# A change to a kernel

A Trainium2 kernel in Tile. Each change is traced through the code before it is run; then its result is given, and at the end why.

## The inputs

From the reference program:

~~~python
kernel_name = 'mk_adj_resnorm_d2_adj_512_70ba11'
def setup_inputs(seed: int = 0):
    np.random.seed(seed)
    _w = jnp.asarray
    def _rec_inputs():
        import jax
        import jax.numpy as jnp
        _gk = jax.random.key(seed)
        x = -0.0005207 + 1.001 * jax.random.normal(jax.random.fold_in(_gk, 1), (64, 256, 512), jnp.float32)
        _a = jax.random.bernoulli(jax.random.fold_in(_gk, 2), 0.0625, (64, 256, 256))
        _a = jnp.logical_or(_a, jnp.eye(256, dtype=bool))
        _af = _a.astype(jnp.float32)
        adj = _af
        _nm = jnp.ones((64, 256), dtype=bool)
        nodemask = _nm
        return x, adj, nodemask
    x, adj, nodemask = _rec_inputs()
    def _L0_gnn_setup():
        import jax, jax.numpy as jnp
        import numpy as np
        N = 4096
        F_IN = 512
        UNITS = 64
        HEADS = 8
        NEG_BIG = -10000000000.0
        key = jax.random.key(seed)
        ks = jax.random.split(key, 7)
        X = jax.random.normal(ks[0], (1, N, F_IN), dtype=jnp.float32)
        A = (jax.random.uniform(ks[1], (1, N, N)) < 0.008).astype(jnp.float32)
        A = jnp.maximum(A, jnp.eye(N, dtype=jnp.float32)[None])
        glorot = lambda k, shp: jax.random.uniform(k, shp, jnp.float32, -1.0, 1.0) * jnp.sqrt(6.0 / (shp[-2] + shp[-1]))
        W = glorot(ks[2], (HEADS, F_IN, UNITS))
        b = jnp.zeros((HEADS, UNITS), dtype=jnp.float32)
        a_self = glorot(ks[3], (HEADS, UNITS, 1))[..., 0]
        a_neigh = glorot(ks[4], (HEADS, UNITS, 1))[..., 0]
        return {'X': X, 'A': A, 'W': W, 'b': b, 'a_self': a_self, 'a_neigh': a_neigh}
    _L0_gnn_all = _L0_gnn_setup()
    _L0_gnn_in = {k: v for k, v in _L0_gnn_all.items() if k in ('W', 'b', 'a_self', 'a_neigh', )}
    del _L0_gnn_all
    def _L1_gnn_setup():
        import jax, jax.numpy as jnp
        import numpy as np
        HEADS = 8
        DIM_HEAD = 64
        LA = 0.33
        LD = 0.33
        LG = 0.33
        key = jax.random.key(seed)
        ks = jax.random.split(key, 6)
        B, N, D = (4, 1024, 512)
        inner = HEADS * DIM_HEAD
        x = jax.random.normal(ks[0], (B, N, D), jnp.float32)
        mask = jax.random.uniform(ks[1], (B, N)) < 0.9
        adjacency_mat = (jax.random.uniform(ks[2], (B, N, N)) < 0.05).astype(jnp.float32)
        distance_mat = jax.random.uniform(ks[3], (B, N, N), jnp.float32) * 5.0
        W_qkv = jax.random.normal(ks[4], (D, inner * 3), jnp.float32) * 0.02
        W_out = jax.random.normal(ks[5], (inner, D), jnp.float32) * 0.02
        b_out = jnp.zeros((D,), jnp.float32)
        return {'x': x, 'mask': mask, 'adjacency_mat': adjacency_mat, 'distance_mat': distance_mat, 'W_qkv': W_qkv, 'W_out': W_out, 'b_out': b_out}
    _L1_gnn_all = _L1_gnn_setup()
    _L1_gnn_in = {k: v for k, v in _L1_gnn_all.items() if k in ('W_qkv', 'W_out', 'b_out', )}
    del _L1_gnn_all
    return {
        "x": x,
        "adj": adj,
        "nodemask": nodemask,
        "L0_gnn_W": _L0_gnn_in["W"],
        "L0_gnn_b": _L0_gnn_in["b"],
        "L0_gnn_a_self": _L0_gnn_in["a_self"],
        "L0_gnn_a_neigh": _L0_gnn_in["a_neigh"],
        "L1_gnn_W_qkv": _L1_gnn_in["W_qkv"],
        "L1_gnn_W_out": _L1_gnn_in["W_out"],
        "L1_gnn_b_out": _L1_gnn_in["b_out"],
    }
~~~

## The kernel

This version passes the check below.

~~~python
from contextlib import ExitStack
import concourse.bass as bass
import concourse.tile as tile
from concourse import mybir
from concourse.masks import make_identity
from concourse._compat import with_exitstack
FT = mybir.dt.float32
U8 = mybir.dt.uint8
AF = mybir.ActivationFunctionType
ALU = mybir.AluOpType
AX = mybir.AxisListType
@with_exitstack
def kernel_body(
    ctx: ExitStack,
    tc: tile.TileContext,
    x: bass.AP,
    adj: bass.AP,
    nodemask: bass.AP,
    w0: bass.AP,
    b0: bass.AP,
    a_self: bass.AP,
    a_neigh: bass.AP,
    w_qkv: bass.AP,
    w_out: bass.AP,
    b_out: bass.AP,
    out: bass.AP,
):
    nc = tc.nc
    P = 128
    NB, N, F = x.shape
    H, _, U = w0.shape
    T = N // P
    C = F // P
    HG = H // 2
    UA = U + 1
    NEG = 1e10
    HIDE = 2.0**100
    TINY = 1e-30
    LA = 0.33
    L_BOTH = 0.33
    EPS = 1e-5
    consts = ctx.enter_context(tc.tile_pool(name="consts", bufs=1))
    io = ctx.enter_context(tc.tile_pool(name="io", bufs=3))
    work = ctx.enter_context(tc.tile_pool(name="work", bufs=2))
    small = ctx.enter_context(tc.tile_pool(name="small", bufs=4))
    dram = ctx.enter_context(
        tc.tile_pool(name="dram", bufs=3, space=bass.MemoryType.DRAM)
    )
    psum = ctx.enter_context(
        tc.tile_pool(name="psum", bufs=2, space=bass.MemoryType.PSUM)
    )
    def ps_tile(shape, name):
        return psum.tile(shape, FT, tag="mm", name=name, bufs=4)
    matmul = nc.tensor.matmul
    def transpose(dst, src):
        nc.tensor.transpose(dst, src, ident[: src.shape[0], : src.shape[0]])
    traced, last = set(), {}
    def in_order():
        new = []
        for ins in reversed(nc.cur_bb.bb.instructions):
            if ins.name in traced:
                break
            traced.add(ins.name)
            new.append(ins)
        for ins in reversed(new):
            if ins.engine == mybir.EngineType.SP:
                continue
            if ins.engine in last:
                tc.add_manual_dep(
                    ins,
                    last[ins.engine],
                    mybir.DependencyInfo(
                        mybir.DependencyClass.NoSync, mybir.DependencyReason.DATA
                    ),
                    reason="order of the source",
                )
            last[ins.engine] = ins.name
    X, ADJ, MROW = {}, {}, {}
    def load(b):
        X[b] = io.tile([P, T, F], FT, tag="x", name=f"x_{b}", bufs=3)
        nc.sync.dma_start(X[b], x[b].rearrange("(t p) f -> p t f", p=P))
        ADJ[b] = io.tile([P, T, N], FT, tag="adj", name=f"adj_{b}", bufs=3)
        nc.sync.dma_start(ADJ[b], adj[b].rearrange("(t p) n -> p t n", p=P))
        MROW[b] = io.tile([P, N], U8, tag="mask", name=f"mask_{b}", bufs=4)
        nc.sync.dma_start(MROW[b], nodemask[b].partition_broadcast(P))
    load(0)
    w0_sb = consts.tile([P, C, H, U], FT, name="w0_sb")
    for c in range(C):
        nc.sync.dma_start(
            w0_sb[:, c], w0[:, c * P : (c + 1) * P, :].rearrange("h p u -> p h u")
        )
    mask_sb = io.tile([NB, N], U8, tag="mask", name="mask_sb", bufs=4)
    nc.sync.dma_start(mask_sb, nodemask)
    b0_bc = consts.tile([P, F], FT, name="b0_bc")
    nc.scalar.dma_start(b0_bc, b0.rearrange("h u -> (h u)").partition_broadcast(P))
    bo_bc = consts.tile([P, F], FT, name="bo_bc")
    nc.scalar.dma_start(bo_bc, b_out.partition_broadcast(P))
    wqkv_sb = consts.tile([P, C, 3, H, U], FT, name="wqkv_sb")
    for c in range(C):
        for s in range(3):
            nc.scalar.dma_start(
                wqkv_sb[:, c, s],
                w_qkv[c * P : (c + 1) * P, :].rearrange(
                    "p (h s u) -> p s h u", s=3, u=U
                )[:, s],
            )
    wo_sb = consts.tile([P, C, F], FT, name="wo_sb")
    nc.scalar.dma_start(wo_sb, w_out.rearrange("(c p) f -> p c f", p=P))
    ident = consts.tile([P, P], FT, name="ident")
    make_identity(nc, ident)
    eps = consts.tile([P, 1], FT, name="eps")
    nc.vector.memset(eps, EPS)
    neg = consts.tile([P, 1], FT, name="neg")
    nc.vector.memset(neg, -NEG)
    ones = consts.tile([P, P // 4], FT, name="ones")
    nc.vector.memset(ones, 1.0 / LA)
    mhalf = consts.tile([P, T], FT, name="mhalf")
    nc.vector.memset(mhalf, -0.5)
    wa = consts.tile([P, C, 2, H], FT, name="wa")
    for s, a in enumerate((a_self, a_neigh)):
        a_bc = work.tile([P, H, U], FT, tag="oT", name=f"a_bc_{s}", bufs=1)
        nc.sync.dma_start(
            a_bc.rearrange("p h u -> p (h u)"),
            a.rearrange("h u -> (h u)").partition_broadcast(P),
        )
        for c in range(C):
            prod = work.tile([P, H, U], FT, tag="o", name=f"prod_{c}_{s}", bufs=1)
            nc.vector.tensor_mul(prod, w0_sb[:, c], a_bc)
            nc.vector.tensor_reduce(wa[:, c, s], prod, AX.X, ALU.add)
    for c in range(C):
        nc.vector.tensor_scalar_mul(wqkv_sb[:, c, 0], wqkv_sb[:, c, 0], U**-0.5)
    maskf = work.tile([NB, N], FT, tag="far", name="maskf", bufs=1)
    nc.vector.tensor_copy(maskf, mask_sb)
    pm = ps_tile([P, T, NB], "pm")
    for t in range(T):
        transpose(pm[:, t, :], maskf[:, t * P : (t + 1) * P])
    hide = consts.tile([P, T, NB], FT, name="hide")
    nc.vector.tensor_scalar(hide, pm, -1.0, HIDE, op0=ALU.add, op1=ALU.mult)
    m33 = consts.tile([P, T, NB], FT, name="m33")
    nc.vector.tensor_scalar_mul(m33, pm, L_BOTH)
    def transposed(src, dst, b, what):
        def one(t):
            pt = ps_tile([P, C, P], f"pt_{what}_{b}_{t}")
            for c in range(C):
                transpose(pt[:, c, :], src[:, t, c * P : (c + 1) * P])
            nc.scalar.copy(dst[:, :, t * P : (t + 1) * P], pt)
        return one
    def weighted(g, t, weights, v, b, what):
        av = ps_tile([P, HG, UA], f"av_{what}_{b}_{g}_{t}")
        for k in range(HG):
            h = g * HG + k
            for j in range(T):
                matmul(
                    av[:, k, :],
                    weights[h][:, j, t * P : (t + 1) * P],
                    v[:, j, h, :],
                    start=(j == 0),
                    stop=(j == T - 1),
                )
        return av
    def layernorm(dst, src, b, what):
        mv = small.tile([P, T, 2], FT, tag="mv", name=f"mv_{what}_{b}")
        for t in range(T):
            st = small.tile([P, 6], FT, tag="st", name=f"st_{what}_{b}_{t}")
            nc.vector.bn_stats(st, src[:, t, :])
            nc.vector.bn_aggr(mv[:, t, :], st)
        rstd = small.tile([P, T], FT, tag="rstd", name=f"rstd_{what}_{b}")
        nc.gpsimd.tensor_scalar_add(rstd, mv[:, :, 1], EPS)
        nc.gpsimd.tensor_tensor(rstd, rstd, mhalf, op=ALU.pow)
        shift = small.tile([P, T], FT, tag="shift", name=f"shift_{what}_{b}")
        nc.vector.scalar_tensor_tensor(
            shift, mv[:, :, 0], -1.0, rstd, op0=ALU.mult, op1=ALU.mult
        )
        for t in range(T):
            nc.scalar.activation(
                dst[:, t, :],
                src[:, t, :],
                AF.Identity,
                bias=shift[:, t : t + 1],
                scale=rstd[:, t : t + 1],
            )
    V0, GB, CCOL, AT, CT, MF = {}, {}, {}, {}, {}, {}
    def proj0(b):
        xT = work.tile([P, C, N], FT, tag="xT", name=f"xT_{b}")
        feat = work.tile([P, T, H, U], FT, tag="feat", name=f"feat_{b}", bufs=1)
        V0[b] = work.tile([P, T, H, UA], FT, tag="v0", name=f"v0_{b}")
        GB[b] = work.tile([P, H, N + 1], FT, tag="gb", name=f"gb_{b}", bufs=1)
        AT[b] = work.tile([P, T, N], FT, tag="at", name=f"at_{b}")
        CT[b] = work.tile([P, T, N], FT, tag="ct", name=f"ct_{b}", bufs=4)
        ecol = small.tile([P, T, 2, H], FT, tag="ecol", name=f"ecol_{b}", bufs=2)
        CCOL[b] = small.tile([P, T, H], FT, tag="ccol", name=f"ccol_{b}", bufs=2)
        wcol = small.tile([P, T, H], FT, tag="wcol", name=f"wcol_{b}", bufs=2)
        tr = transposed(X[b], xT, b, "x")
        def adjacency():
            pa = ps_tile([P, T, N], f"pa_{b}")
            for j in range(T):
                for t in range(T):
                    transpose(
                        pa[:, j, t * P : (t + 1) * P],
                        ADJ[b][:, t, j * P : (j + 1) * P],
                    )
            far = work.tile([P, T, N], FT, tag="far", name=f"far_{b}", bufs=1)
            nc.scalar.activation(far, pa, AF.Exp, scale=-1.0)
            nc.scalar.activation(AT[b], pa, AF.Exp, bias=neg, scale=NEG)
            nc.vector.tensor_add(CT[b], pa, far)
            mrow = MF[b] = small.tile([P, N], FT, tag="mf", name=f"mf_{b}", bufs=3)
            nc.gpsimd.tensor_copy(mrow, MROW[b])
            for j in range(T):
                nc.vector.scalar_tensor_tensor(
                    CT[b][:, j, :],
                    CT[b][:, j, :],
                    m33[:, j, b : b + 1],
                    mrow,
                    op0=ALU.mult,
                    op1=ALU.mult,
                )
            even = work.tile([P, N], FT, tag="far", name=f"even_{b}", bufs=1)
            nc.gpsimd.tensor_scalar(
                even, mrow, -LA / N, LA / N, op0=ALU.mult, op1=ALU.add
            )
            for j in range(T):
                nc.gpsimd.tensor_add(CT[b][:, j, :], CT[b][:, j, :], even)
        def logits():
            pe = ps_tile([P, T, 2 * H], f"pe_{b}")
            for t in range(T):
                for c in range(C):
                    matmul(
                        pe[:, t, :],
                        xT[:, c, t * P : (t + 1) * P],
                        wa[:, c].rearrange("p s h -> p (s h)"),
                        start=(c == 0),
                        stop=(c == C - 1),
                    )
            nc.vector.tensor_copy(ecol.rearrange("p t s h -> p t (s h)"), pe)
        def rows():
            pr = ps_tile([H, 2, N], f"pr_{b}")
            for s in range(2):
                for t in range(T):
                    transpose(pr[:, s, t * P : (t + 1) * P], ecol[:, t, s, :])
            grow = small.tile([H, N + 1], FT, tag="grow", name=f"grow_{b}", bufs=2)
            nb = small.tile([H, 1], FT, tag="nb", name=f"nb_{b}", bufs=2)
            nc.vector.tensor_reduce(grow[:, N : N + 1], pr[:, 1, :], AX.X, ALU.max)
            nc.vector.tensor_scalar_mul(nb, grow[:, N : N + 1], -0.8)
            nc.scalar.activation(
                grow[:, :N], pr[:, 0, :], AF.Exp, bias=nb, scale=-0.8
            )
            nc.vector.tensor_scalar(
                grow[:, :N], grow[:, :N], 1.0, TINY, op0=ALU.min, op1=ALU.max
            )
            gs = dram.tile([H, N + 1], FT, tag="gs", name=f"gs_{b}")
            nc.sync.dma_start(gs, grow)
            nc.sync.dma_start(
                GB[b].rearrange("p h n -> p (h n)"),
                gs.rearrange("h n -> (h n)").partition_broadcast(P),
            )
        def columns():
            nd = small.tile([P, T, H], FT, tag="nd", name=f"nd_{b}", bufs=2)
            nc.vector.tensor_sub(
                nd,
                ecol[:, :, 1, :],
                GB[b][:, :, N].unsqueeze(1).to_broadcast([P, T, H]),
            )
            nc.scalar.activation(CCOL[b], nd, AF.Exp, scale=0.8)
            nc.scalar.activation(wcol, nd, AF.Exp, scale=0.2)
        def features(t):
            pf = ps_tile([P, F], f"pf_{b}_{t}")
            for c in range(C):
                matmul(
                    pf,
                    xT[:, c, t * P : (t + 1) * P],
                    w0_sb[:, c].rearrange("p h u -> p (h u)"),
                    start=(c == 0),
                    stop=(c == C - 1),
                )
            nc.scalar.copy(feat[:, t].rearrange("p h u -> p (h u)"), pf)
        def scaled(t):
            nc.gpsimd.tensor_mul(
                V0[b][:, t, :, :U],
                feat[:, t],
                wcol[:, t, :].unsqueeze(2).to_broadcast([P, H, U]),
            )
            nc.gpsimd.tensor_copy(V0[b][:, t, :, U], wcol[:, t, :])
        return dict(
            xT=tr,
            logits=logits,
            rows=rows,
            columns=columns,
            adjacency=adjacency,
            features=features,
            scaled=scaled,
        )
    X1 = {}
    def attend0(b):
        o = work.tile([P, T, F], FT, tag="o", name=f"o0_{b}", bufs=1)
        X1[b] = io.tile([P, T, F], FT, tag="x1", name=f"x1_{b}", bufs=3)
        pT = {}
        def weights(h):
            pT[h] = work.tile([P, T, N], FT, tag="pT", name=f"pT_{b}_{h}", bufs=8)
            for j in range(T):
                nc.vector.scalar_tensor_tensor(
                    pT[h][:, j, :],
                    GB[b][:, h, :N],
                    CCOL[b][:, j, h : h + 1],
                    AT[b][:, j, :],
                    op0=ALU.max,
                    op1=ALU.mult,
                )
        def values(g, t):
            av = weighted(g, t, pT, V0[b], b, "h0")
            rec = small.tile([P, HG], FT, tag="rec", name=f"rec0_{b}_{g}_{t}")
            nc.vector.reciprocal(rec, av[:, :, U])
            s = slice(g * HG * U, (g + 1) * HG * U)
            nc.vector.tensor_mul(
                o[:, t, s].rearrange("p (h u) -> p h u", u=U),
                av[:, :, :U],
                rec.unsqueeze(2).to_broadcast([P, HG, U]),
            )
            nc.gpsimd.tensor_add(o[:, t, s], o[:, t, s], b0_bc[:, s])
        def end():
            for t in range(T):
                nc.vector.scalar_tensor_tensor(
                    o[:, t, :], o[:, t, :], 0.0, X[b][:, t, :], op0=ALU.max, op1=ALU.add
                )
            layernorm(X1[b], o, b, "l0")
            X.pop(b)
        return dict(weights=weights, values=values, end=end)
    QK, V1 = {}, {}
    def proj1(b):
        hT = work.tile([P, C, N], FT, tag="xT", name=f"hT_{b}")
        QK[b] = work.tile([P, HG, 2, N], FT, tag="qk", name=f"qk_{b}", bufs=1)
        V1[b] = work.tile([P, T, H, U], FT, tag="v1", name=f"v1_{b}")
        tr = transposed(X1[b], hT, b, "h")
        def qk(g):
            pq = ps_tile([P, 2, N], f"pq_{b}_{g}")
            for s in range(2):
                for c in range(C):
                    matmul(
                        pq[:, s, :],
                        wqkv_sb[:, c, s, 2 * g : 2 * g + 2, :].rearrange(
                            "p h u -> p (h u)"
                        ),
                        hT[:, c, :],
                        start=(c == 0),
                        stop=(c == C - 1),
                    )
            nc.scalar.copy(QK[b][:, g], pq)
        def values(t):
            pv = ps_tile([P, F], f"pv_{b}_{t}")
            for c in range(C):
                matmul(
                    pv,
                    hT[:, c, t * P : (t + 1) * P],
                    wqkv_sb[:, c, 2].rearrange("p h u -> p (h u)"),
                    start=(c == 0),
                    stop=(c == C - 1),
                )
            nc.scalar.copy(V1[b][:, t].rearrange("p h u -> p (h u)"), pv)
        return dict(hT=tr, qk=qk, values=values)
    PROBS, REC = {}, {}
    def softmax1(b):
        PROBS[b] = [
            work.tile([P, 2, T, N], FT, tag="p", name=f"p_{b}_{g}", bufs=6)
            for g in range(HG)
        ]
        REC[b] = work.tile([P, 4, 2, N], FT, tag="rb", name=f"rb_{b}", bufs=1)
        both = {}
        def scores(g):
            pz = psum.tile([P, 2, T, N], FT, tag="sc", name=f"pz_{b}_{g}", bufs=2)
            for j in range(T):
                for r in range(2):
                    rows = slice(r * U, (r + 1) * U)
                    matmul(
                        pz[:, r, j, :],
                        QK[b][rows, g, 1, j * P : (j + 1) * P],
                        QK[b][rows, g, 0, :],
                        start=True,
                        stop=True,
                    )
            p = PROBS[b][g]
            for j in range(T):
                nc.scalar.activation(
                    p[:, :, j, :], pz[:, :, j, :], AF.Exp, bias=hide[:, j, b : b + 1]
                )
            both[g] = work.tile([P, 2, N], FT, tag="both", name=f"both_{b}_{g}", bufs=3)
            nc.vector.scalar_tensor_tensor(
                both[g], p[:, :, 0, :], TINY, p[:, :, 1, :], op0=ALU.add, op1=ALU.add
            )
        def sums(pd, g):
            for r in range(2):
                k = 2 * (g % 2) + r
                matmul(
                    pd[k * 32 : (k + 1) * 32, g // 2, :],
                    ones,
                    both[g][:, r, :],
                    start=True,
                    stop=True,
                    tile_position=(0, 32 * k),
                )
        def reciprocals():
            pd = ps_tile([P, 2, N], f"pd_{b}")
            for g in range(HG):
                sums(pd, g)
            rec = work.tile([P, 2, N], FT, tag="rec1", name=f"rec1_{b}", bufs=1)
            nc.vector.reciprocal(rec, pd)
            nc.vector.tensor_mul(
                rec, rec, MF[b].unsqueeze(1).to_broadcast([P, 2, N])
            )
            rs = dram.tile([4, 2, N], FT, tag="rs", name=f"rs_{b}")
            nc.sync.dma_start(rs, rec[0:P:32])
            nc.sync.dma_start(
                REC[b].rearrange("p k g n -> p (k g n)"),
                rs.rearrange("k g n -> (k g n)").partition_broadcast(P),
            )
        return dict(scores=scores, reciprocals=reciprocals)
    def attend1(b):
        oT = work.tile([P, C, N], FT, tag="oT", name=f"oT_{b}", bufs=1)
        av = {}
        def weights(g):
            p = PROBS[b][g]
            for r in range(2):
                k = 2 * (g % 2) + r
                nc.gpsimd.tensor_mul(
                    p[:, r],
                    p[:, r],
                    REC[b][:, k, g // 2, :].unsqueeze(1).to_broadcast([P, T, N]),
                )
                nc.vector.tensor_add(p[:, r], p[:, r], CT[b])
        def values(g):
            if g % 2 == 0:
                av[0] = ps_tile([P, 2, N], f"av1_{b}_{g}")
            for j in range(T):
                for r in range(2):
                    matmul(
                        av[0][r * U : (r + 1) * U, g % 2, :],
                        V1[b][:, j, 2 * g + r, :],
                        PROBS[b][g][:, r, j, :],
                        start=(j == 0),
                        stop=(j == T - 1),
                    )
            if g % 2 == 1:
                nc.scalar.copy(oT[:, g - 1 : g + 1, :], av[0])
        def residual():
            for t in range(T):
                nc.gpsimd.tensor_add(X1[b][:, t, :], X1[b][:, t, :], bo_bc)
        def project(t):
            po = ps_tile([P, F], f"po_{b}_{t}")
            for c in range(C):
                matmul(
                    po,
                    oT[:, c, t * P : (t + 1) * P],
                    wo_sb[:, c, :],
                    start=(c == 0),
                    stop=(c == C - 1),
                )
            nc.vector.tensor_add(X1[b][:, t, :], po, X1[b][:, t, :])
        def end():
            layernorm(X1[b], X1[b], b, "l1")
            nc.sync.dma_start(out[b].rearrange("(t p) f -> p t f", p=P), X1[b])
        return dict(
            weights=weights, residual=residual, values=values, project=project, end=end
        )
    stages = dict(
        proj0=proj0, attend0=attend0, proj1=proj1, softmax1=softmax1, attend1=attend1
    )
    S = {}
    def do(stage, b, step, *args):
        if 0 <= b < NB:
            if (stage, b) not in S:
                S[stage, b] = stages[stage](b)
            S[stage, b][step](*args)
            in_order()
    def attention0_beside_projections1(b):
        do("proj1", b - 1, "qk", 0)
        do("attend0", b, "weights", 4)
        do("attend0", b, "weights", 5)
        do("attend1", b - 2, "weights", 0)
        do("proj1", b - 1, "qk", 1)
        do("attend0", b, "weights", 6)
        do("attend0", b, "weights", 7)
        do("attend0", b, "values", 0, 0)
        do("attend1", b - 2, "weights", 1)
        do("proj1", b - 1, "qk", 2)
        do("attend0", b, "values", 0, 1)
        do("attend1", b - 2, "weights", 2)
        do("proj1", b - 1, "qk", 3)
        do("attend0", b, "values", 1, 0)
        do("attend1", b - 2, "weights", 3)
        do("proj1", b - 1, "values", 0)
        do("attend0", b, "values", 1, 1)
        do("proj0", b + 1, "xT", 0)
        do("proj0", b + 1, "xT", 1)
        do("attend0", b, "end")
        do("attend1", b - 2, "residual")
        do("proj1", b - 1, "values", 1)
    def attention1_beside_projections0(b):
        for g in range(HG):
            do("attend1", b - 2, "values", g)
        do("softmax1", b - 1, "scores", 0)
        do("softmax1", b - 1, "scores", 1)
        do("proj0", b + 1, "logits")
        do("proj0", b + 1, "features", 0)
        do("softmax1", b - 1, "scores", 2)
        do("softmax1", b - 1, "scores", 3)
        do("proj0", b + 1, "rows")
        do("attend1", b - 2, "project", 0)
        do("proj0", b + 1, "adjacency")
        do("softmax1", b - 1, "reciprocals")
        do("proj0", b + 1, "features", 1)
        do("proj1", b, "hT", 0)
        do("proj1", b, "hT", 1)
        do("proj0", b + 1, "columns")
        for t in range(T):
            do("proj0", b + 1, "scaled", t)
        do("attend1", b - 2, "project", 1)
        do("attend1", b - 2, "end")
        for h in range(HG):
            do("attend0", b + 1, "weights", h)
    if NB > 1:
        load(1)
    for b in range(-1, NB + 2):
        if 0 <= b and b + 2 < NB:
            load(b + 2)
        attention0_beside_projections1(b)
        attention1_beside_projections0(b)
_INS = [
    "x",
    "adj",
    "nodemask",
    "L0_gnn_W",
    "L0_gnn_b",
    "L0_gnn_a_self",
    "L0_gnn_a_neigh",
    "L1_gnn_W_qkv",
    "L1_gnn_W_out",
    "L1_gnn_b_out",
]
def kernel(**inputs):
    import numpy as _np
    import concourse.bacc as _bacc
    import concourse.tile as _tile
    from concourse import mybir as _mybir
    from concourse.bass_utils import run_bass_kernel_spmd as _run
    nc = _bacc.Bacc("TRN2", target_bir_lowering=False, num_devices=1)
    arrays, args = {}, []
    for name in _INS:
        a = _np.ascontiguousarray(inputs[name])
        if a.dtype == _np.bool_:
            a = a.view(_np.uint8)
        arrays[f"in_{name}_dram"] = a
        args.append(
            nc.dram_tensor(
                f"in_{name}_dram",
                a.shape,
                _mybir.dt.from_np(a.dtype),
                kind="ExternalInput",
            ).ap()
        )
    args.append(
        nc.dram_tensor(
            "out_0_dram", inputs["x"].shape, _mybir.dt.float32, kind="ExternalOutput"
        ).ap()
    )
    with _tile.TileContext(nc) as tc:
        kernel_body(tc, *args)
    r = _run(nc, [arrays], core_ids=[0])
    return r.results[0]["out_0_dram"]
~~~

## The check

Each version is built for the chip and then run in the instruction-level simulator with its race detector on. The run must end, and the outputs must be finite and agree with the reference within bounds. A version can fail by a data race, a semaphore race, a deadlock, NaN or inf, wrong values, a read of memory that it has not written, or a refusal by the build. The simulator fills memory that was never written with NaN and refuses most reads of bytes that still belong to an earlier tile. Tile gives a tile its slot at its first write; tiles of one tag take their slots in the order in which the code first writes them, while other ready work may be reordered; a deadlock over slots is found when the kernel is built. The race detector takes semaphore waits and drains, with what follows from them, as order. Queue order serves between TensorE's matmuls and transposes, except in the row-tile case below; on another engine it does not order a compute instruction's write after an earlier compute instruction's read, whatever the distance. It also counts as data races, when nothing orders them, two engines on one PSUM bank and 32-partition quadrant, reads included; two matmuls from different row tiles of one tiling mode into one bank and quadrant; and two Pool instructions in which different Q7 cores both read or both write the same 16 partitions, the cores being counted from each operand's start partition. A wait on an engine's compute instruction covers its earlier compute instructions. Most reads of SBUF or PSUM bytes last written under another tensor's name are refused, padding included.

## Change 1, to the kernel above

~~~diff
--- before.py
+++ after.py
@@ -85,27 +85,46 @@
         nc.sync.dma_start(MROW[b], nodemask[b].partition_broadcast(P))
     load(0)
     w0_sb = consts.tile([P, C, H, U], FT, name="w0_sb")
+    a_bc = [
+        work.tile([P, H, U], FT, tag=tag, name=f"a_bc_{tag}", bufs=bufs)
+        for tag, bufs in (("oT", 1), ("p", 8))
+    ]
+    mask_sb = io.tile([NB, N], U8, tag="mask", name="mask_sb", bufs=4)
     for c in range(C):
         nc.sync.dma_start(
             w0_sb[:, c], w0[:, c * P : (c + 1) * P, :].rearrange("h p u -> p h u")
         )
-    mask_sb = io.tile([NB, N], U8, tag="mask", name="mask_sb", bufs=4)
-    nc.sync.dma_start(mask_sb, nodemask)
+        if c == 0:
+            nc.sync.dma_start(mask_sb, nodemask)
+            for a, dst in zip((a_self, a_neigh), a_bc):
+                nc.sync.dma_start(
+                    dst.rearrange("p h u -> p (h u)"),
+                    a.rearrange("h u -> (h u)").partition_broadcast(P),
+                )
     b0_bc = consts.tile([P, F], FT, name="b0_bc")
-    nc.scalar.dma_start(b0_bc, b0.rearrange("h u -> (h u)").partition_broadcast(P))
-    bo_bc = consts.tile([P, F], FT, name="bo_bc")
-    nc.scalar.dma_start(bo_bc, b_out.partition_broadcast(P))
+    nc.sync.dma_start(b0_bc, b0.rearrange("h u -> (h u)").partition_broadcast(P))
+    if NB > 1:
+        load(1)
     wqkv_sb = consts.tile([P, C, 3, H, U], FT, name="wqkv_sb")
-    for c in range(C):
-        for s in range(3):
-            nc.scalar.dma_start(
+    for s in range(3):
+        for c in range(C):
+            nc.sync.dma_start(
                 wqkv_sb[:, c, s],
                 w_qkv[c * P : (c + 1) * P, :].rearrange(
                     "p (h s u) -> p s h u", s=3, u=U
                 )[:, s],
             )
+    KG = P // (N // 16)
+    rowmask = consts.tile([P, NB, 16], U8, name="rowmask")
+    for k in range(KG):
+        nc.sync.dma_start(
+            rowmask[k * P // KG : (k + 1) * P // KG],
+            nodemask.rearrange("b (n c) -> n b c", c=16),
+        )
+    bo_bc = consts.tile([P, F], FT, name="bo_bc")
+    nc.sync.dma_start(bo_bc, b_out.partition_broadcast(P))
     wo_sb = consts.tile([P, C, F], FT, name="wo_sb")
-    nc.scalar.dma_start(wo_sb, w_out.rearrange("(c p) f -> p c f", p=P))
+    nc.sync.dma_start(wo_sb, w_out.rearrange("(c p) f -> p c f", p=P))
     ident = consts.tile([P, P], FT, name="ident")
     make_identity(nc, ident)
     eps = consts.tile([P, 1], FT, name="eps")
@@ -116,19 +135,6 @@
     nc.vector.memset(ones, 1.0 / LA)
     mhalf = consts.tile([P, T], FT, name="mhalf")
     nc.vector.memset(mhalf, -0.5)
-    wa = consts.tile([P, C, 2, H], FT, name="wa")
-    for s, a in enumerate((a_self, a_neigh)):
-        a_bc = work.tile([P, H, U], FT, tag="oT", name=f"a_bc_{s}", bufs=1)
-        nc.sync.dma_start(
-            a_bc.rearrange("p h u -> p (h u)"),
-            a.rearrange("h u -> (h u)").partition_broadcast(P),
-        )
-        for c in range(C):
-            prod = work.tile([P, H, U], FT, tag="o", name=f"prod_{c}_{s}", bufs=1)
-            nc.vector.tensor_mul(prod, w0_sb[:, c], a_bc)
-            nc.vector.tensor_reduce(wa[:, c, s], prod, AX.X, ALU.add)
-    for c in range(C):
-        nc.vector.tensor_scalar_mul(wqkv_sb[:, c, 0], wqkv_sb[:, c, 0], U**-0.5)
     maskf = work.tile([NB, N], FT, tag="far", name="maskf", bufs=1)
     nc.vector.tensor_copy(maskf, mask_sb)
     pm = ps_tile([P, T, NB], "pm")
@@ -138,6 +144,15 @@
     nc.vector.tensor_scalar(hide, pm, -1.0, HIDE, op0=ALU.add, op1=ALU.mult)
     m33 = consts.tile([P, T, NB], FT, name="m33")
     nc.vector.tensor_scalar_mul(m33, pm, L_BOTH)
+    wa = consts.tile([P, C, 2, H], FT, name="wa")
+    for c in range(C):
+        for s in range(2):
+            prod = work.tile([P, H, U], FT, tag="o", name=f"prod_{c}_{s}", bufs=1)
+            nc.vector.tensor_mul(prod, w0_sb[:, c], a_bc[s])
+            nc.vector.tensor_reduce(wa[:, c, s], prod, AX.X, ALU.add)
+    def scale_q():
+        for c in range(C):
+            nc.vector.tensor_scalar_mul(wqkv_sb[:, c, 0], wqkv_sb[:, c, 0], U**-0.5)
     def transposed(src, dst, b, what):
         def one(t):
             pt = ps_tile([P, C, P], f"pt_{what}_{b}_{t}")
@@ -179,19 +194,19 @@
                 bias=shift[:, t : t + 1],
                 scale=rstd[:, t : t + 1],
             )
-    V0, GB, CCOL, AT, CT, MF = {}, {}, {}, {}, {}, {}
+    V0, GB, CCOL, AT, CT = {}, {}, {}, {}, {}
     def proj0(b):
         xT = work.tile([P, C, N], FT, tag="xT", name=f"xT_{b}")
         feat = work.tile([P, T, H, U], FT, tag="feat", name=f"feat_{b}", bufs=1)
         V0[b] = work.tile([P, T, H, UA], FT, tag="v0", name=f"v0_{b}")
         GB[b] = work.tile([P, H, N + 1], FT, tag="gb", name=f"gb_{b}", bufs=1)
-        AT[b] = work.tile([P, T, N], FT, tag="at", name=f"at_{b}")
-        CT[b] = work.tile([P, T, N], FT, tag="ct", name=f"ct_{b}", bufs=4)
         ecol = small.tile([P, T, 2, H], FT, tag="ecol", name=f"ecol_{b}", bufs=2)
         CCOL[b] = small.tile([P, T, H], FT, tag="ccol", name=f"ccol_{b}", bufs=2)
         wcol = small.tile([P, T, H], FT, tag="wcol", name=f"wcol_{b}", bufs=2)
         tr = transposed(X[b], xT, b, "x")
         def adjacency():
+            AT[b] = work.tile([P, T, N], FT, tag="at", name=f"at_{b}", bufs=1)
+            CT[b] = work.tile([P, T, N], FT, tag="ct", name=f"ct_{b}", bufs=3)
             pa = ps_tile([P, T, N], f"pa_{b}")
             for j in range(T):
                 for t in range(T):
@@ -203,7 +218,7 @@
             nc.scalar.activation(far, pa, AF.Exp, scale=-1.0)
             nc.scalar.activation(AT[b], pa, AF.Exp, bias=neg, scale=NEG)
             nc.vector.tensor_add(CT[b], pa, far)
-            mrow = MF[b] = small.tile([P, N], FT, tag="mf", name=f"mf_{b}", bufs=3)
+            mrow = small.tile([P, N], FT, tag="mf", name=f"mf_{b}", bufs=1)
             nc.gpsimd.tensor_copy(mrow, MROW[b])
             for j in range(T):
                 nc.vector.scalar_tensor_tensor(
@@ -237,7 +252,7 @@
             for s in range(2):
                 for t in range(T):
                     transpose(pr[:, s, t * P : (t + 1) * P], ecol[:, t, s, :])
-            grow = small.tile([H, N + 1], FT, tag="grow", name=f"grow_{b}", bufs=2)
+            grow = small.tile([H, N + 1], FT, tag="grow", name=f"grow_{b}", bufs=1)
             nb = small.tile([H, 1], FT, tag="nb", name=f"nb_{b}", bufs=2)
             nc.vector.tensor_reduce(grow[:, N : N + 1], pr[:, 1, :], AX.X, ALU.max)
             nc.vector.tensor_scalar_mul(nb, grow[:, N : N + 1], -0.8)
@@ -272,7 +287,7 @@
                     start=(c == 0),
                     stop=(c == C - 1),
                 )
-            nc.scalar.copy(feat[:, t].rearrange("p h u -> p (h u)"), pf)
+            nc.vector.tensor_add(feat[:, t].rearrange("p h u -> p (h u)"), pf, b0_bc)
         def scaled(t):
             nc.gpsimd.tensor_mul(
                 V0[b][:, t, :, :U],
@@ -315,7 +330,6 @@
                 av[:, :, :U],
                 rec.unsqueeze(2).to_broadcast([P, HG, U]),
             )
-            nc.gpsimd.tensor_add(o[:, t, s], o[:, t, s], b0_bc[:, s])
         def end():
             for t in range(T):
                 nc.vector.scalar_tensor_tensor(
@@ -359,10 +373,9 @@
     PROBS, REC = {}, {}
     def softmax1(b):
         PROBS[b] = [
-            work.tile([P, 2, T, N], FT, tag="p", name=f"p_{b}_{g}", bufs=6)
+            work.tile([P, 2, T, N], FT, tag="p", name=f"p_{b}_{g}", bufs=8)
             for g in range(HG)
         ]
-        REC[b] = work.tile([P, 4, 2, N], FT, tag="rb", name=f"rb_{b}", bufs=1)
         both = {}
         def scores(g):
             pz = psum.tile([P, 2, T, N], FT, tag="sc", name=f"pz_{b}_{g}", bufs=2)
@@ -396,35 +409,46 @@
                     stop=True,
                     tile_position=(0, 32 * k),
                 )
-        def reciprocals():
+        REC1 = {}
+        def row_sums():
             pd = ps_tile([P, 2, N], f"pd_{b}")
             for g in range(HG):
                 sums(pd, g)
-            rec = work.tile([P, 2, N], FT, tag="rec1", name=f"rec1_{b}", bufs=1)
-            nc.vector.reciprocal(rec, pd)
-            nc.vector.tensor_mul(
-                rec, rec, MF[b].unsqueeze(1).to_broadcast([P, 2, N])
-            )
+            den = work.tile([P, 2, N], FT, tag="den", name=f"den_{b}", bufs=1)
+            nc.scalar.copy(den, pd)
+            ds = dram.tile([4, 2, N], FT, tag="ds", name=f"ds_{b}")
+            nc.sync.dma_start(ds, den[0:P:32])
+            rec = REC1[0] = small.tile(
+                [P, 16], FT, tag="rec1", name=f"rec1_{b}", bufs=2
+            )
+            nc.sync.dma_start(rec, ds.rearrange("k g (m c) -> (k g m) c", c=16))
+        def invert():
+            rec = REC1[0]
+            nc.vector.reciprocal(rec, rec)
+            nc.vector.tensor_mul(rec, rec, rowmask[:, b])
+            REC[b] = work.tile([P, 4, 2, N], FT, tag="rb", name=f"rb_{b}", bufs=1)
             rs = dram.tile([4, 2, N], FT, tag="rs", name=f"rs_{b}")
-            nc.sync.dma_start(rs, rec[0:P:32])
+            nc.sync.dma_start(rs.rearrange("k g (m c) -> (k g m) c", c=16), rec)
             nc.sync.dma_start(
                 REC[b].rearrange("p k g n -> p (k g n)"),
                 rs.rearrange("k g n -> (k g n)").partition_broadcast(P),
             )
-        return dict(scores=scores, reciprocals=reciprocals)
+        return dict(scores=scores, sums=row_sums, invert=invert)
     def attend1(b):
         oT = work.tile([P, C, N], FT, tag="oT", name=f"oT_{b}", bufs=1)
         av = {}
         def weights(g):
-            p = PROBS[b][g]
-            for r in range(2):
-                k = 2 * (g % 2) + r
-                nc.gpsimd.tensor_mul(
-                    p[:, r],
-                    p[:, r],
-                    REC[b][:, k, g // 2, :].unsqueeze(1).to_broadcast([P, T, N]),
-                )
-                nc.vector.tensor_add(p[:, r], p[:, r], CT[b])
+            p, k = PROBS[b][g], 2 * (g % 2)
+            nc.vector.tensor_mul(
+                p,
+                p,
+                REC[b][:, k : k + 2, g // 2, :]
+                .unsqueeze(2)
+                .to_broadcast([P, 2, T, N]),
+            )
+            nc.vector.tensor_add(
+                p, p, CT[b].unsqueeze(1).to_broadcast([P, 2, T, N])
+            )
         def values(g):
             if g % 2 == 0:
                 av[0] = ps_tile([P, 2, N], f"av1_{b}_{g}")
@@ -469,27 +493,41 @@
                 S[stage, b] = stages[stage](b)
             S[stage, b][step](*args)
             in_order()
+    def start():
+        do("proj0", 0, "xT", 0)
+        do("proj0", 0, "xT", 1)
+        do("proj0", 0, "features", 0)
+        do("proj0", 0, "features", 1)
+        do("proj0", 0, "logits")
+        do("proj0", 0, "rows")
+        do("proj0", 0, "adjacency")
+        do("proj0", 0, "columns")
+        for t in range(T):
+            do("proj0", 0, "scaled", t)
+        for h in range(HG):
+            do("attend0", 0, "weights", h)
     def attention0_beside_projections1(b):
         do("proj1", b - 1, "qk", 0)
         do("attend0", b, "weights", 4)
         do("attend0", b, "weights", 5)
-        do("attend1", b - 2, "weights", 0)
         do("proj1", b - 1, "qk", 1)
         do("attend0", b, "weights", 6)
         do("attend0", b, "weights", 7)
         do("attend0", b, "values", 0, 0)
-        do("attend1", b - 2, "weights", 1)
+        do("softmax1", b - 2, "invert")
+        do("attend1", b - 2, "weights", 0)
         do("proj1", b - 1, "qk", 2)
         do("attend0", b, "values", 0, 1)
-        do("attend1", b - 2, "weights", 2)
+        do("attend1", b - 2, "weights", 1)
         do("proj1", b - 1, "qk", 3)
         do("attend0", b, "values", 1, 0)
-        do("attend1", b - 2, "weights", 3)
+        do("attend1", b - 2, "weights", 2)
         do("proj1", b - 1, "values", 0)
         do("attend0", b, "values", 1, 1)
         do("proj0", b + 1, "xT", 0)
         do("proj0", b + 1, "xT", 1)
         do("attend0", b, "end")
+        do("attend1", b - 2, "weights", 3)
         do("attend1", b - 2, "residual")
         do("proj1", b - 1, "values", 1)
     def attention1_beside_projections0(b):
@@ -504,8 +542,8 @@
         do("proj0", b + 1, "rows")
         do("attend1", b - 2, "project", 0)
         do("proj0", b + 1, "adjacency")
-        do("softmax1", b - 1, "reciprocals")
         do("proj0", b + 1, "features", 1)
+        do("softmax1", b - 1, "sums")
         do("proj1", b, "hT", 0)
         do("proj1", b, "hT", 1)
         do("proj0", b + 1, "columns")
@@ -515,13 +553,48 @@
         do("attend1", b - 2, "end")
         for h in range(HG):
             do("attend0", b + 1, "weights", h)
-    if NB > 1:
-        load(1)
-    for b in range(-1, NB + 2):
-        if 0 <= b and b + 2 < NB:
+    def end():
+        b = NB - 1
+        do("proj1", b, "qk", 0)
+        do("proj1", b, "qk", 1)
+        do("softmax1", b - 1, "invert")
+        do("softmax1", b, "scores", 0)
+        do("softmax1", b, "scores", 1)
+        do("attend1", b - 1, "weights", 0)
+        do("attend1", b - 1, "weights", 1)
+        do("proj1", b, "qk", 2)
+        do("proj1", b, "qk", 3)
+        do("softmax1", b, "scores", 2)
+        do("softmax1", b, "scores", 3)
+        do("proj1", b, "values", 0)
+        do("softmax1", b, "sums")
+        do("attend1", b - 1, "weights", 2)
+        do("attend1", b - 1, "weights", 3)
+        do("proj1", b, "values", 1)
+        do("attend1", b - 1, "residual")
+        do("attend1", b, "residual")
+        for g in range(HG):
+            do("attend1", b - 1, "values", g)
+        do("softmax1", b, "invert")
+        do("attend1", b, "weights", 0)
+        do("attend1", b - 1, "project", 0)
+        do("attend1", b - 1, "project", 1)
+        for g in range(HG):
+            if g > 0:
+                do("attend1", b, "weights", g)
+            do("attend1", b, "values", g)
+        do("attend1", b - 1, "end")
+        do("attend1", b, "project", 0)
+        do("attend1", b, "project", 1)
+        do("attend1", b, "end")
+    start()
+    scale_q()
+    for b in range(NB):
+        if b + 2 < NB:
             load(b + 2)
         attention0_beside_projections1(b)
         attention1_beside_projections0(b)
+    end()
 _INS = [
     "x",
     "adj",
~~~

### Trace

Step 1. The hunks in order.
- Preamble DMAs: all move to `nc.sync`. `a_bc` becomes two tiles, on tag "oT" and tag "p" (bufs 8). `load(1)` moves up and `rowmask` [128, 64, 16] U8 is new.
- `wa` is computed later, and the query scaling becomes `scale_q`.
- `proj0`: AT goes to bufs 1, CT from 4 to 3, `mf` from 3 to 1, `grow` from 2 to 1. `MF` disappears.
- `features`: the ACT copy becomes a DVE `tensor_add` of `pf` and `b0_bc`. The Pool add of `b0_bc` in `values` goes.
- `softmax1`: tag "p" goes from 6 to 8. `reciprocals` splits into `sums` (tiles `pd`, `den`, `ds`, `rec1`) and `invert` (`rs`, REC).
- `attend1.weights`: two whole-tile DVE instructions replace four, two of them on Pool.
- Schedule: `start`, `end`, a moved `invert`, and `features(1)` now ahead of `sums`.

Step 2. Preamble. With N = 256, `KG = 128 // 16 = 8`, and slice k is partitions 16k to 16k+15. The source is [16, 64, 16], so all 128 partitions of `rowmask` are written. `a_bc[1]` takes one "p" slot and is last read by the `prod` loop. `p_0_0` is written in iteration 1, so that slot is long free. `mask_sb` is written by its DMA before `maskf` reads it. No fault here.

Step 3. Layout of the new reciprocal. `den[0:P:32]` gives [4, 2, 256], and "(k g m) c" with c = 16 gives 4·2·16 = 128 rows. Row p has m = p mod 16, which is the `rowmask` partition pattern, so the mask lands on the right nodes. `rec` is [128, 16], and `rowmask[:, b]` is [128, 16] with dtype U8. The Trainium skill says VectorE computes in fp32 and converts stream elements, so the mixed dtype is legal. The inversion is exact in layout.

Step 4. `weights(g)`: `REC[b][:, k : k + 2, g // 2, :]` is [P, 2, N], broadcast over T. For g = 3, k = 2 and the slice is rows 2 and 3 with g // 2 = 1, matching `k = 2 * (g % 2) + r`. CT is broadcast over r. Both operands have three free dimensions and the output equals the first input element for element. Values agree with the old code.

Step 5. The bias: `feat + b0`, weighted by `wcol` and normalised by a denominator built from the same `wcol`, gives the average plus b0. That equals the old sum, so it closes.

Step 6. Space, in bytes per partition.
- consts: 8192 + 2048 + 2048 + 24576 + 8192 + 512 + 128 + 256 + 512 + 512 + 1024 + 96 = 48096.
- io: 12288 + 6144 + 1024 + 12288 = 31744.
- work: oT 4096, o 4096, far 2048, xT 8192, feat 4096, v0 8320, gb 8224, at 2048, ct 6144, pT 16384, qk 8192, v1 8192, p 32768, rb 8192, both 6144, den 2048, in total 129184.
- small: about 3552.

The sum is 212576 against about 212,800. It fits by about 200 bytes, so space is a small risk only.

Step 7. Reduced slots, in middle trip b. AT[b+1] is written in `adjacency`, after `weights` 4 to 7 of b read AT[b]. CT[b+1] needs CT[b-2], last read by `attend1(b-2)` `weights` 3 in the first half. "p": four tiles of b-2 and four of b-1 make eight. REC[b-2] follows the last read of REC[b-3] in trip b-1. `grow` and `mf` are each reused a whole trip later. All of these close by source order.

Step 8. The tag "both": `both[g] = work.tile(..., tag="both", ..., bufs=3)`, with HG = 4 tiles per batch. All four are written by DVE in `scores(0..3)`, and they are read only in `sums(pd, g)`. So `both[3]` cannot be written until `sums(pd, 0)` has run on TensorE. `in_order` chains every non-SP engine in source order, so all DVE instructions traced after `scores(3)` sit behind `both[3]`. Question: can TensorE reach `sums(pd, 0)` without any of those?

Step 9. Between `scores(3)` and `sums`, the PSUM tag "mm" (bufs 4) is used as follows.
- Old order: `rows` (`pr`), `project` 0 (`po`), `adjacency` (`pa`), `reciprocals` (`pd`). Four tiles, four slots. Earlier tiles (`pe`, `pf` of `features(0)`, the `av1` pair) are drained by instructions that precede `both[3]`. So TensorE reaches `sums(pd, 0)`, `both[0]` is freed and DVE goes on. This fits exactly.
- New order: `pr`, `po`, `pa`, `pf` of `features(1)`, `pd`. Five tiles, four slots.

Step 10. Which of the first four can be freed before `pd` is written?
- `pr` is read by `nc.vector.tensor_reduce(grow[:, N : N + 1], pr[:, 1, :], ...)`, behind `both[3]`.
- `po` is read by `nc.vector.tensor_add(X1[b][:, t, :], po, ...)`, behind `both[3]`.
- `pa` is read by ACT and by `nc.vector.tensor_add(CT[b], pa, far)`, behind `both[3]`.
- `pf` is now read by `nc.vector.tensor_add(feat[:, t]..., pf, b0_bc)`, behind `both[3]`. Even as an ACT copy it would follow the `rows` Exp, which waits for `nb` from DVE.

None can be freed.

Step 11. The trips.
- b = 0: `softmax1(-1)` is skipped by `if 0 <= b < NB`.
- b = 1: `softmax1(0)` is present, but `attend1(-1)` `project` is skipped. The tiles are `pr`, `pa`, `pf`, `pd`: four, and it passes.
- b = 2: `attend1(0)` `project` 0 is present. The fifth tile `pd_1` finds no slot. The cycle is: `both_1_3` waits for the release of `both_1_0`; that waits for `sums(pd, 0)`; that waits for a "mm" slot; that waits for DVE work chained behind `both_1_3`.

When `both_1_3` is due, the three slots hold `both_1_0`, `both_1_1` and `both_1_2`, all unread, so it has no other slot.

Step 12. Could reordering save it? TensorE and DVE order is fixed by `add_manual_dep`, and tiles of one tag take slots in code order, so `pd` cannot pass `pf`. No freedom remains.

Step 13. Remaining places. In `end`, between `scores(3)` and `sums` only `pv` is added, which is harmless. The `ds` and `rs` DRAM round trips are tracked as tiles.

Step 14. Weighing. The slot cycle at b = 2 holds on every schedule and would be found at the build. The thin margin of space, about 200 bytes, is a lesser doubt, and no race or wrong value was found. The forecast is a deadlock over the "both" and "mm" slots.

Verdict before the run: it deadlocks (chance of passing: 5 in 100).

### Result

The version deadlocked.

~~~text
DeadlockException: Deadlock detected!
Tile x_6_1491 (needed by I-1492, InstDMACopy from kernel.py::81) is waiting for a slot of tag 'x' of pool 'io' (bufs=3); all of that tag's slots are held by x_3_463, x_4_763, x_5_1127.
Tile mask_8_2223 (needed by I-2224, InstDMACopy from kernel.py::85) is waiting for a slot of tag 'mask' of pool 'io' (bufs=4); all of that tag's slots are held by mask_4_767, mask_5_1131, mask_6_1495, mask_7_1859.
Tile both_1_3_1007 (needed by I-1008, InstTensorScalarPtr from kernel.py::398) is waiting for a slot of tag 'both' of pool 'work' (bufs=3); all of that tag's slots are held by both_1_0_964, both_1_1_973, both_1_2_998.
Tile adj_7_1857 (needed by I-1858, InstDMACopy from kernel.py::83) is waiting for a slot of tag 'adj' of pool 'io' (bufs=3); all of that tag's slots are held by adj_4_765, adj_5_1129, adj_6_1493.
Tile pd_1_1054 (needed by I-1055, InstMatmult from kernel.py::404) is waiting for a slot of tag 'mm' of pool 'psum' (bufs=4); all of that tag's slots are held by pa_3_1031, pf_3_1_1048, po_0_0_1023, pr_3_1009.
If the tiles on a line above must be live at the same time, raise bufs= for their tag or give some of them another tag.
  line 636, in kernel: with _tile.TileContext(nc) as tc:
~~~

## Why change 1 failed

Another version passed the same check. Against the failing version:

~~~diff
--- before.py
+++ after.py
@@ -87,7 +87,7 @@
     w0_sb = consts.tile([P, C, H, U], FT, name="w0_sb")
     a_bc = [
         work.tile([P, H, U], FT, tag=tag, name=f"a_bc_{tag}", bufs=bufs)
-        for tag, bufs in (("oT", 1), ("p", 8))
+        for tag, bufs in (("oT", 1), ("p", 7))
     ]
     mask_sb = io.tile([NB, N], U8, tag="mask", name="mask_sb", bufs=4)
     for c in range(C):
@@ -373,7 +373,7 @@
     PROBS, REC = {}, {}
     def softmax1(b):
         PROBS[b] = [
-            work.tile([P, 2, T, N], FT, tag="p", name=f"p_{b}_{g}", bufs=8)
+            work.tile([P, 2, T, N], FT, tag="p", name=f"p_{b}_{g}", bufs=7)
             for g in range(HG)
         ]
         both = {}
@@ -394,7 +394,7 @@
                 nc.scalar.activation(
                     p[:, :, j, :], pz[:, :, j, :], AF.Exp, bias=hide[:, j, b : b + 1]
                 )
-            both[g] = work.tile([P, 2, N], FT, tag="both", name=f"both_{b}_{g}", bufs=3)
+            both[g] = work.tile([P, 2, N], FT, tag="both", name=f"both_{b}_{g}", bufs=4)
             nc.vector.scalar_tensor_tensor(
                 both[g], p[:, :, 0, :], TINY, p[:, :, 1, :], op0=ALU.add, op1=ALU.add
             )
@@ -565,16 +565,16 @@
         do("proj1", b, "qk", 2)
         do("proj1", b, "qk", 3)
         do("softmax1", b, "scores", 2)
-        do("softmax1", b, "scores", 3)
-        do("proj1", b, "values", 0)
-        do("softmax1", b, "sums")
         do("attend1", b - 1, "weights", 2)
         do("attend1", b - 1, "weights", 3)
-        do("proj1", b, "values", 1)
+        do("proj1", b, "values", 0)
         do("attend1", b - 1, "residual")
         do("attend1", b, "residual")
         for g in range(HG):
             do("attend1", b - 1, "values", g)
+        do("softmax1", b, "scores", 3)
+        do("proj1", b, "values", 1)
+        do("softmax1", b, "sums")
         do("softmax1", b, "invert")
         do("attend1", b, "weights", 0)
         do("attend1", b - 1, "project", 0)
~~~

The message names the cycle. `both_1_3` waits for a slot of tag "both", declared `bufs=3` although each batch writes four. The three held slots are `both_1_0` to `both_1_2`, which only `sums(pd, g)` reads. `pd_1` waits for a slot of "mm" (`bufs=4`), held by `pr_3`, `po_0_0`, `pa_3` and `pf_3_1`. Each of those has a VectorE reader traced after `scores(3)`, and `in_order` chains VectorE behind the stalled `both_1_3` write.

The passing kernel also had `bufs=3`, but its order put `reciprocals` before `features(1)`, so only `pr`, `po`, `pa` and `pd` came: four tiles for four slots. The change moved `features(1)` ahead of `sums`, and `pd` became the fifth. The x, adj and mask lines are loads queued behind.

The repair's `bufs=4` for "both" lets `both_1_3` be written without waiting for `sums`, which cures the cycle. Tag "p" falls to 7, saving 4096 bytes against the 2048 added. At seven slots, `sums` in `end` can no longer precede the `values` of batch b - 1, which free the slot for the last "p" tile; the repair moves `scores(3)` and `sums` behind them.

The deciding rules, slots handed out in write order and the chained engines, come from the check's text and the code.

On a chip. The build stops while the instructions are being ordered, so no program exists and nothing reaches a chip.

The trace in hindsight. The forecast was right, and by the real cause. Steps 8 to 11 decided it: four "both" tiles on three slots, five "mm" tiles on four, first met at b = 2. The message names the same holders, `po_0_0`, `pr_3`, `pa_3`, `pf_3_1`.

The space total of step 6 recounts to 212576, leaving about 200 bytes under about 212,800. A fourth "both" slot beside eight "p" slots would give 214624, over the limit. The result settles the b = 2 cycle. Step 13's reading of `end` and the layout checks of steps 3 to 5 were not run in this version.

To carry over. When a step that takes a PSUM slot is moved ahead of the one that frees another tag's slots, count the tiles of both tags between the stalled write and its release, trip by trip, with the engine order that the code forces.
